# A change to a kernel

A Trainium2 kernel in Tile. Each change is traced through the code before it is run; then its result is given, and at the end why.

## The inputs

The reference program's inputs, by name, type and shape:

~~~text
x: float32 [64, 32, 256]
ctx_1024: float32 [64, 257, 128]
mask_BxS2_bf1: bool [64, 257]
L0_xattn_Wq: float32 [256, 2048]
L0_xattn_Wk: float32 [128, 1024]
L0_xattn_Wv: float32 [128, 1024]
L0_xattn_Wo: float32 [2048, 256]
L0_attn_Wqkv_w: float32 [768, 256]
L0_attn_Wqkv_b: float32 [768]
L0_attn_out_w: float32 [256, 256]
L0_attn_out_b: float32 [256]
L0_ffn_router_w: float32 [64, 256]
L0_ffn_w_gate: float32 [64, 256, 96]
L0_ffn_w_up: float32 [64, 256, 96]
L0_ffn_w_down: float32 [64, 96, 256]
L1_xattn_Wq: float32 [256, 2048]
L1_xattn_Wk: float32 [128, 2048]
L1_xattn_Wv: float32 [128, 2048]
L1_xattn_Wo: float32 [2048, 256]
L1_xattn_gq: float32 [128]
L1_xattn_gk: float32 [128]
L1_attn_wq_codes: float32 [256, 2048]
L1_attn_wq_scales: float32 [8, 2048]
L1_attn_bq: float32 [2048]
L1_attn_wk_codes: float32 [256, 2048]
L1_attn_wk_scales: float32 [8, 2048]
L1_attn_bk: float32 [2048]
L1_attn_wv_codes: float32 [256, 2048]
L1_attn_wv_scales: float32 [8, 2048]
L1_attn_bv: float32 [2048]
L1_attn_wo_codes: float32 [2048, 256]
L1_attn_wo_scales: float32 [64, 256]
L1_attn_bo: float32 [256]
L1_ffn_gate_w: float32 [256, 8]
L1_ffn_fc1_w: float32 [8, 256, 256]
L1_ffn_fc1_b: float32 [8, 256]
L1_ffn_fc2_w: float32 [8, 256, 256]
L1_ffn_fc2_b: float32 [8, 256]
L1_ffn_alpha: float32 [8]
~~~

## The kernel

This version passes the check below. Parts that the changes do not touch are left out, as marked.

~~~python
from contextlib import ExitStack
import concourse.bass as bass
import concourse.tile as tile
from concourse import mybir
from concourse.masks import make_identity
from concourse._compat import with_exitstack
F32 = mybir.dt.float32
FR = mybir.dt.float32r
I32 = mybir.dt.int32
U8 = mybir.dt.uint8
AF = mybir.ActivationFunctionType
ALU = mybir.AluOpType
AX = mybir.AxisListType
PSUM = bass.MemoryType.PSUM
DRAM = bass.MemoryType.DRAM
T, D, B, S = 2048, 256, 64, 32
KV, KVP, CD = 257, 258, 128
H, HD = 16, 128
NT = T // 128
GT = 2
NG = NT // GT
GN = GT * 128
BIG = 1e30
SCALE = float(1.0 / (HD ** 0.5))
EPS = 1e-5
QTB = 6
PB = 2
VOB = 1
HP = 3500
MORE = 2
BADE = "a"
WQ = lambda nc: nc.sync
DQ = lambda nc, k: nc.gpsimd if k == "vo" else nc.sync
GB = 10
GS = 4
XTB = 4
LN1 = 1
QNB = 2
PIPE = 3
UXB = 4
UIB = 4
UYB = 3
EHE = "a"
ELE = "v"
CCB = 4
NBE = lambda nc: nc.vector
TAGS = ("xp", "xq", "wd", "mw0", "mw", "mr", "mp0", "mpq", "mp")
BANKS0 = "aaabbccc"
BANKS1 = "ccqqaabb"
PN = "c"
ATB = 2
VOL = 2
KNB = 2
QTAG = "q"
PTAG = "q"
YTAG = "c"
XTAG = "c"
BANKSB = "ccabrkkk"
NORM = {"a": "avav", "d": "avav"}
KN_MODE = lambda n, q: "AAAAB"[(n * 4 + q) % 5]
REB = 3
BANKSE = "aacccfbb"
BANKSF = "ffggyyyy"
NF = 3
NR = 2
FPS = 2
GA = 6
C1 = (512, 256)
FILL0 = 5
FILLN = 12
RT = "f"
PFH = 2
PFT = 3
RTN = (1, 1, 1, 1)
E, F, CAP = 64, 96, 64
XW = D + 1 + E
TP = T + CAP
STAGES = ("L0_xattn", "L0_attn", "L0_ffn", "L1_xattn", "L1_attn", "L1_ffn")
class Tags:
    def __init__(self, k, es, name, bufs, side):
        self.k, self.es, self.name, self.bufs, self.side, self.pools = k, es, name, bufs, side, {}
    def tile(self, shape, dtype, name, tag=None, bufs=None):
        t = tag or name
        if t not in self.pools:
            self.pools[t] = self.k.pool(self.es, f"{self.name}_{t}", bufs or self.bufs, self.side)
        return self.pools[t].tile(shape, dtype, name=name, tag=t)
class K:
    def __init__(self, ctx, tc, io, out):
        self.ctx, self.tc, self.nc, self.io = ctx, tc, tc.nc, io
        nc = self.nc
        self.const = self.pool(ctx, "const", 1)
        self.dram = ctx.enter_context(tc.tile_pool(name="dram", bufs=1, space=DRAM))
        self.ln = self.pool(ctx, "ln", 2)
        self.ident = self.const.tile([128, 128], F32, name="ident")
        make_identity(nc, self.ident)
        self.mhalf = self.const.tile([128, 32], F32, name="mhalf")
        nc.gpsimd.memset(self.mhalf, -0.5)
        self.ccd = None
        self.slots()
        self.over = self.const.tile([1, 1], I32, name="over")
        self.xs = [io["x"]]
        for i, st in enumerate(STAGES):
            if st == "L0_ffn":
                if i:
                    self.xs[i] = self.x3[0][:T, :]
            self.xs.append(out if i == len(STAGES) - 1 else self.dram.tile([T, D], F32, name=f"x{i}"))
    def slots(self):
        nc = self.nc
        self.x3 = [self.dram.tile([2 * TP, D], F32, name=f"x3{k}") for k in range(2)]
        self.xbuf = self.dram.tile([1 + E * CAP, XW], F32, name="xbuf")
        self.xbuf1 = [self.dram.tile([1 + 8 * C1[h], D + 1], F32, name=f"xbuf1{h}") for h in range(2)]
        self.ybuf1 = [self.dram.tile([n * GN * 2, D], F32, name=f"ybuf1{h}") for h, n in enumerate((GA, NG - GA))]
    def empty(self, pool):
        nc = self.nc
        z = pool.tile([128, 1 + XW], F32, name="empty", bufs=1)
        nc.gpsimd.memset(z, 0.0)
        nc.gpsimd.memset(z[:, 0:1], 16384.0)
        nc.sync.dma_start(z[:, D + 1 : D + 2], self.io["rdum"])
        todo = []
        if "L0_ffn" in STAGES:
            todo += [(self.xbuf[1 + i * 128 : 1 + (i + 1) * 128, :], 1) for i in range(E * CAP // 128)]
            for k in range(2):
                for j in range(2):
                    todo += [(self.x3[k][j * TP + i : j * TP + min(i + 128, TP), :], 1) for i in range(0 if k or j else T, TP, 128)]
        if "L1_ffn" in STAGES:
            for b, a in zip(self.xbuf1, self.ybuf1):
                todo += [(b[1 + i : 129 + i, :], 0) for i in range(0, b.shape[0] - 1, 128)] + [(a[i : i + 128, :], 1) for i in range(0, a.shape[0], 128)]
        def fill(n, after=None):
            if after is not None and todo:
                nc.gpsimd.tensor_scalar(z[:, 1:2], after.bitcast(I32), 0.0, 0.0, ALU.mult, ALU.add)
            for _ in range(min(n, len(todo))):
                d, c = todo.pop(0)
                r, w = d.shape
                nc.sync.dma_start(d, z[:r, c : c + w])
        return fill
    def pool(self, es, name, bufs, side="left"):
        return es.enter_context(self.tc.tile_pool(name=name, bufs=bufs, side=side, reuse_waits="tile"))
    def tags(self, es, name, bufs, side="left"):
        return Tags(self, es, name, bufs, side) if name in TAGS else self.pool(es, name, bufs, side)
    def banks(self, es, name, tags):
        self.ps = {t: es.enter_context(self.tc.tile_pool(name=f"ps{name}{t}", bufs=tags.count(t), space=PSUM, reuse_waits="tile"))
                   for t in dict.fromkeys(tags)}
    def stage(self, nm):
        i = STAGES.index(nm)
        self.src, self.dst = self.xs[i], self.xs[i + 1]
    def load_x(self, g, nm):
        xt = self.ln.tile([128, GT, D], F32, name=f"xt_{nm}{g}", tag="xt", bufs=XTB)
        self.nc.sync.dma_start(xt, self.src[g * GN : (g + 1) * GN, :].rearrange("(t p) d -> p t d", p=128))
        return xt
    def store_x(self, t, x):
        self.nc.sync.dma_start(self.dst[t * 128 : (t + 1) * 128, :], x)
    def psum(self, name, tag):
        return self.ps[tag].tile([128, 512], F32, name=name, tag=tag)
    def mm3(self, out, lh, ll, rh, rl, start, stop):
        ps = [(lh, rh)] + ([(lh, rl)] if rl is not None else []) + ([(ll, rh)] if ll is not None else [])
        for k, (a, b) in enumerate(ps):
            self.nc.tensor.matmul(out, a, b, start=start and k == 0, stop=stop and k == len(ps) - 1)
    def mm3r(self, out, ks):
        n = len(ks)
        for k, (lh, ll, rh, rl) in enumerate(ks):
            self.nc.tensor.matmul(out, lh, rh, start=k == 0, stop=False)
            self.nc.tensor.matmul(out, ll, rh, start=False, stop=False)
        for k, (lh, ll, rh, rl) in enumerate(ks):
            self.nc.tensor.matmul(out, lh, rl, start=False, stop=k == n - 1)
    def gcopy(self, out, src):
        self.nc.gpsimd.tensor_scalar(out, src, 1.0, 0.0, ALU.mult, ALU.add)
    def split(self, hi, lo, src, he="a", le="v"):
        nc = self.nc
        if he == "a":
            nc.scalar.copy(hi, src)
        elif he == "v":
            nc.vector.tensor_copy(hi, src)
        else:
            self.gcopy(hi, src)
        e = nc.vector if le == "v" else nc.gpsimd
        e.tensor_tensor(lo, src, hi.bitcast(F32), ALU.subtract)
    def layernorm(self, xt, nm, xn):
        nc = self.nc
        st = self.ln.tile([128, GT, 6], F32, name=f"st_{nm}", tag="st")
        mv = self.ln.tile([128, GT, 2], F32, name=f"mv_{nm}", tag="mv")
        ve = self.ln.tile([128, GT], F32, name=f"ve_{nm}", tag="ve")
        rs = self.ln.tile([128, GT], F32, name=f"rs_{nm}", tag="rs")
        for i in range(GT):
            nc.vector.bn_stats(st[:, i, :], xt[:, i, :])
            nc.vector.bn_aggr(mv[:, i, :], st[:, i, :])
        nc.gpsimd.tensor_scalar(ve, mv[:, :, 1], 1.0, EPS, ALU.mult, ALU.add)
        nc.gpsimd.tensor_tensor(rs, ve, self.mhalf[:, :GT], ALU.pow)
        for i in range(GT):
            nc.vector.tensor_scalar(xn[:, i, :], xt[:, i, :], mv[:, i, 0:1], rs[:, i : i + 1], ALU.subtract, ALU.mult)
    def transposed(self, nm, xn, tag="c"):
        pt = self.psum(f"pT_{nm}", tag)
        p4 = pt.rearrange("p (c i t) -> p c i t", c=2, i=GT)
        for i in range(GT):
            for c in range(2):
                self.nc.tensor.transpose(p4[:, c, i, :], xn[:, i, c * 128 : (c + 1) * 128], self.ident)
        return pt.rearrange("p (c t) -> p c t", c=2)
    def layernorm_T(self, xt, nm, pool, bufs=1):
        return self.split_T(self.layernorm_of(xt, nm, pool, bufs), nm, pool, bufs)
    def layernorm_of(self, xt, nm, pool, bufs=1):
        xn = pool.tile([128, GT, D], F32, name=f"xn_{nm}", tag="xn", bufs=bufs)
        self.layernorm(xt, nm, xn)
        return xn
    def split_T(self, xn, nm, pool, bufs=1):
        xh = pool.tile([128, 2, GN], FR, name=f"xh_{nm}", tag="xh", bufs=bufs)
        xl = pool.tile([128, 2, GN], FR, name=f"xl_{nm}", tag="xl", bufs=bufs)
        self.split(xh, xl, self.transposed(nm, xn))
        return xh, xl
    def fold0(self, wp, fp):
        nc, io = self.nc, self.io
        wqk_h = wp.tile([128, 2, H, CD], FR, name="wqk_h")
        wqk_l = wp.tile([128, 2, H, CD], FR, name="wqk_l")
        for h4 in range(4):
            wq = fp.tile([128, 4, D], F32, name=f"f0wq{h4}", tag="f0wq")
            wk = fp.tile([128, 2, CD], F32, name=f"f0wk{h4}", tag="f0wk")
            nc.sync.dma_start(wq, io["L0_WqT"][:, h4 * 4 : h4 * 4 + 4, :])
            nc.sync.dma_start(wk, io["L0_WkT"][:, h4 * 2 : h4 * 2 + 2, :])
            for c in range(2):
                pt = self.psum(f"f0q{h4}{c}", "c")
                for j in range(4):
                    nc.tensor.matmul(pt[:, j * 128 : (j + 1) * 128], wq[:, j, c * 128 : (c + 1) * 128], wk[:, j // 2, :], start=True, stop=True)
                self.split(wqk_h[:, c, h4 * 4 : h4 * 4 + 4, :], wqk_l[:, c, h4 * 4 : h4 * 4 + 4, :],
                           pt.rearrange("p (h c) -> p h c", h=4))
        return wqk_h, wqk_l
    def fold_vo(self, nm, wp, fp, wv_of, wo, tag):
        nc, io = self.nc, self.io
        wvo = tuple(wp.tile([128, H, D], FR, name=f"wvo{nm}_{k}") for k in "hl")
        for h2 in range(8):
            sl = slice(h2 * 2, h2 * 2 + 2)
            o = fp.tile([128, 2, D], F32, name=f"fo{nm}{h2}", tag="fo")
            nc.sync.dma_start(o, io[wo][:, sl, :])
            v = wv_of(h2)
            pt = self.psum(f"f{nm}v{h2}", tag)
            for j in range(2):
                nc.tensor.matmul(pt[:, j * 256 : (j + 1) * 256], v[:, j % v.shape[1], :], o[:, j, :], start=True, stop=True)
            self.split(wvo[0][:, sl, :], wvo[1][:, sl, :], pt.rearrange("p (h c) -> p h c", h=2))
        return wvo
    def mask_bias(self, pool):
        nc = self.nc
        m8 = pool.tile([B, KV], U8, name="m8", bufs=1)
        mb = pool.tile([B, KV], F32, name="mb", bufs=1)
        self.mbias = self.dram.tile([B, KV], F32, name="mbias")
        nc.sync.dma_start(m8, self.io["mask"])
        nc.vector.tensor_scalar(mb, m8, BIG, -BIG, ALU.mult, ALU.add)
        nc.sync.dma_start(self.mbias, mb)
    def vo_last(self, nm, vos, pool, wvo_h, wvo_l, tag):
        nc, io = self.nc, self.io
        raw = pool.tile([128, 512], F32, name=f"cl{nm}", tag="sc")[:, :B]
        chl = pool.tile([128, 512], FR, name=f"clh{nm}", tag="sc")
        ch, cl = chl[:, :B], chl[:, B : 2 * B]
        nc.sync.dma_start(raw, io["ctxL"])
        self.split(ch, cl, raw, he="g", le="g")
        for h2 in range(8):
            vh = pool.tile([128, 512], FR, name=f"vlh{nm}{h2}", tag="hi")
            vl = pool.tile([128, 512], F32, name=f"vll{nm}{h2}", tag="co")
# ... lines 255 to 263 left out
    def xattn_setup(self):
        nc = self.nc
        self.pl = [self.const.tile([128, 48], F32, name=f"pl{i}") for i in range(2)]
        self.m_b = self.const.tile([48, 4], F32, name="m_b")
        nc.sync.dma_start(self.m_b, self.io["m_b"])
    def q_tiles(self, nm, g, f):
        return [tuple(self.xqt.tile([128, 4, 8, 32], FR, name=f"q{k}{nm}{g}{i}{f}", tag="qt" + k, bufs=QTB) for k in "hl")
                for i in range(GT)]
    def q_store(self, qt, h2, pt):
        src = pt.rearrange("p (h i b q) -> p i h b q", h=2, i=GT, b=4)
        for i in range(GT):
            hi, lo = (a[:, :, (h2 % 4) * 2 : (h2 % 4) * 2 + 2, :].rearrange("p b h q -> p h b q") for a in qt[h2 // 4][i])
            self.split(hi, lo, src[:, i])
# ... lines 277 to 290 left out
    def xattn_tile(self, nm, t, i, cur, nxt, wvo_h, wvo_l, vos, vol):
# ... lines 292 to 294 left out
        vo = late.tile([48, 4, D], FR, name=f"vo{nm}{t}", tag="vo", bufs=VOB)
# ... lines 296 to 299 left out
        ath = [late.tile([128, H // 2, 128], FR, name=f"ath{nm}{t}{f}", tag="ath", bufs=ATB) for f in range(2)]
        atl = [late.tile([128, H // 2, 128], FR, name=f"atl{nm}{t}{f}", tag="atl", bufs=ATB) for f in range(2)]
        pls = late.tile([128, 4, 4], F32, name=f"pls{nm}{t}", tag="pls", bufs=2)
        plh = late.tile([128, 4, 4], FR, name=f"plh{nm}{t}", tag="plh", bufs=2)
        for j in range(4):
            b = t * 4 + j
            cc = self.xcc.tile([128, 2 * KVP + 4 * CD], FR, name=f"cc{nm}{b}", tag="cc", bufs=CCB)
            cTh, cTl = (cc[:, k * KVP : (k + 1) * KVP] for k in range(2))
            cNh, cNl = (cc[:, 2 * KVP + k * 2 * CD : 2 * KVP + (k + 1) * 2 * CD].rearrange("p (k c) -> p k c", k=2) for k in range(2))
            if nm == "a" or not self.ccd:
                cT = pool.tile([128, KVP], F32, name=f"cT{nm}{b}", tag="cT", bufs=2)
                cN = pool.tile([128, 2, CD], F32, name=f"cN{nm}{b}", tag="cN", bufs=2)
# ... lines 312 to 319 left out
            P = late.tile([128, 4, KVP], F32, name=f"P{nm}{b}", tag="P", bufs=PB)
            mx = pool.tile([128, 4], F32, name=f"mx{nm}{b}", tag="mx", bufs=3)
            sm = pool.tile([128, 4], F32, name=f"sm{nm}{b}", tag="sm", bufs=3)
            rc = pool.tile([128, 4], F32, name=f"rc{nm}{b}", tag="rc", bufs=3)
# ... lines 324 to 340 left out
            for k in range(2):
                pth = late.tile([128, 512], FR, name=f"pth{nm}{b}{k}", tag="pth", bufs=2)
                ptl = late.tile([128, 512], FR, name=f"ptl{nm}{b}{k}", tag="ptl", bufs=2)
# ... lines 344 to 353 left out
            if nxt:
                nxt[1](i * 4 + j)
            for _ in range(VOL):
                next(vol, None)
        if not t:
# ... lines 359 to 367 left out
        pm = late.tile([48, 4, 4, 32], FR, name=f"pm{nm}{t}", tag="pm", bufs=1)
# ... lines 369 to 377 left out
    def L0_xattn(self):
        nc, tc = self.nc, self.tc
        self.stage("L0_xattn")
        self.ccd = [self.dram.tile([128, 2 * KVP + 4 * CD], F32, name=f"ccd{b}") for b in range(B)]
        with ExitStack() as es:
# ... lines 383 to 385 left out
            with ExitStack() as e2:
                fp = self.pool(e2, "f0", 2, "right")
                wqk_h, wqk_l = self.fold0(wq, fp)
                def wv_of(h2):
                    v = fp.tile([128, 1, CD], F32, name=f"f0wv{h2}", tag="f0wv")
                    nc.sync.dma_start(v, self.io["L0_WvT"][:, h2 : h2 + 1, :])
                    return v
# ... lines 393 to 397 left out
            def softmax(b):
                mb = self.xp.tile([128, KV], F32, name=f"mb0{b}", tag="mb", bufs=2)
                nc.sync.dma_start(mb, self.mbias[b : b + 1, :].broadcast_to([128, KV]))
                def f(ch, ps, P, mx, sm):
                    nc.vector.tensor_tensor_reduce(P, ps[:, :KV], mb, -SCALE, BIG / 128, ALU.add, ALU.min, accum_out=mx)
                    nc.scalar.activation(P, P, AF.Exp, bias=mx, scale=-1.0, accum_out=sm)
                return f
# ... lines 405 to 407 left out
                def step(h2):
                    if h2 % 4 == 0:
                        step.qt.append(self.q_tiles("a", g, h2 // 4))
                    pt = self.psum(f"q0{g}{h2}", "c")
                    for i in range(2):
                        for c in range(2):
                            self.mm3(pt[:, i * GN : (i + 1) * GN], wqk_h[:, c, h2 * 2 + i, :], wqk_l[:, c, h2 * 2 + i, :],
                                     xh[:, c, :], xl[:, c, :], c == 0, c == 1)
                    self.q_store(step.qt, h2, pt)
# ... lines 417 to 420 left out
            vos = self.dram.tile([B, 4, 3, 4 * D], F32, name="vosa")
# ... lines 422 to 424 left out
    def load_split(self, pool, tmp, nm, src, shape, he="g", le="g", parts=1, bufs=None, tag="ld_raw"):
        hi = pool.tile(shape, FR, name=nm + "_hi", tag=nm + "_hi", bufs=bufs)
        lo = pool.tile(shape, FR, name=nm + "_lo", tag=nm + "_lo", bufs=bufs)
        step = shape[1] // parts
        for p in range(parts):
            raw = tmp.tile([shape[0], step] + shape[2:], F32, name=f"{nm}_raw{p}", tag=tag)
            sl = slice(p * step, (p + 1) * step)
            self.nc.sync.dma_start(raw, src[:, sl, :])
            self.split(hi[:, sl, :], lo[:, sl, :], raw, he=he, le=le)
        return hi, lo
    def L0_attn(self, es):
        nc, tc, io = self.nc, self.tc, self.io
        AD = 16
        asc = float(1.0 / AD ** 0.5)
        if True:
# ... lines 440 to 445 left out
            bqk = wp.tile([128, 4], F32, name="bqk")
            bv = wp.tile([128, D], F32, name="bv0")
            bo = wp.tile([128, D], F32, name="bo0")
            mk = wp.tile([128, 8], F32, name="mk8")
            mv = wp.tile([128, 4], F32, name="mk4")
# ... lines 451 to 455 left out
            def group(g):
# ... lines 457 to 459 left out
                qk = ap.tile([128, 4, GN], F32, name=f"qk{g}", tag="qk")
# ... lines 461 to 468 left out
                for i in range(GT):
# ... lines 470 to 474 left out
                    v = ap.tile([128, D], F32, name=f"v{t}", tag="v")
                    nc.vector.tensor_tensor(v, pv[:, :D], bv, ALU.add)
                    vd = self.dram.tile([4, 32, D], F32, name=f"vd{t}", tag="vd", bufs=4)
                    nc.sync.dma_start(vd.rearrange("b k d -> (b k) d"), v)
                    vr = ap.tile([128, 4, D], F32, name=f"vr{t}", tag="vr")
                    for r in range(4):
                        nc.sync.dma_start(vr[r * 32 : (r + 1) * 32], vd.rearrange("b k d -> k b d"))
                    vb = ap.tile([128, 4, 4, 4, AD], F32, name=f"vb{t}", tag="vb")
# ... lines 483 to 486 left out
                    qb = ap.tile([128, 2, 4, 8, 32], F32, name=f"qb{t}", tag="qb")
# ... lines 488 to 500 left out
                    mx = ap.tile([128, 16], F32, name=f"amx{t}", tag="amx")
                    sm = ap.tile([128, 16], F32, name=f"asm{t}", tag="asm")
                    rc = ap.tile([128, 16], F32, name=f"arc{t}", tag="arc")
                    P = ap.tile([128, 16, 32], F32, name=f"aP{t}", tag="aP")
                    PT = ap.tile([128, 16, 32], F32, name=f"aPT{t}", tag="aPT")
# ... lines 506 to 520 left out
                    ah = ap.tile([128, 2, 128], FR, name=f"ah{t}", tag="ah")
                    al = ap.tile([128, 2, 128], FR, name=f"al{t}", tag="al")
# ... lines 523 to 531 left out
    def L0_router(self, es, keep):
        nc, tc, io = self.nc, self.tc, self.io
        BF = mybir.dt.bfloat16
        if True:
# ... lines 536 to 538 left out
            self.off = keep.tile([128, 1], F32, name="off")
            rtok = rp.tile([128, NT], F32, name="rtok0")
            nc.sync.dma_start(self.off, io["off"])
            nc.sync.dma_start(rtok, io["rtok0"])
            rw = rp.tile([128, 2, E], F32, name="rw")
            nc.sync.dma_start(rw, io["router_T"])
            ecol = rp.tile([128, E], F32, name="ecol")
            nc.sync.dma_start(ecol, io["ecol"].broadcast_to([128, E]))
            ut32 = rp.tile([128, 128], F32, name="ut32")
            nc.sync.dma_start(ut32, io["ut"])
            ut = rp.tile([128, 128], BF, name="ut")
            on = rp.tile([128, 128], BF, name="on")
            nc.vector.tensor_copy(ut, ut32)
            nc.gpsimd.memset(on, 1.0)
            M = rp.tile([128, NT, E], BF, name="M")
            def group(g, xt):
                X = r2.tile([128, GT, XW], F32, name=f"xn_c{g}", tag="xnf")
# ... lines 556 to 558 left out
                xT = r2.tile([128, 2, GN], F32, name=f"xT_c{g}", tag="xTf")
                nc.scalar.copy(xT, self.transposed(f"c{g}", xn, "r"))
                for i in range(GT):
# ... lines 562 to 565 left out
                    l8 = r2.tile([128, 8], F32, name=f"l8{t}", tag="l8")
                    nb = r2.tile([128, 1], F32, name=f"nb{t}", tag="nbr")
                    sm = r2.tile([128, 1], F32, name=f"rs{t}", tag="rsm")
                    s = r2.tile([128, E], F32, name=f"sc{t}", tag="scr")
                    s2 = r2.tile([128, E], F32, name=f"s2{t}", tag="s2r")
                    m8 = r2.tile([128, 8], F32, name=f"m8{t}", tag="m8r")
# ... lines 572 to 587 left out
                    V = r2.tile([128, E], F32, name=f"V{t}", tag="Vr")
                    pe = r2.tile([128, E], F32, name=f"pe{t}", tag="per")
                    d8 = r2.tile([128, 8], F32, name=f"d8{t}", tag="d8r")
                    si = r2.tile([128, 8], F32, name=f"si{t}", tag="sir")
                    sii = r2.tile([128, 8], I32, name=f"sii{t}", tag="siir")
# ... lines 593 to 605 left out
    def L0_experts(self, es):
        nc, tc, io = self.nc, self.tc, self.io
        xbuf = self.xbuf
        if True:
            r2 = self.tags(es, "re", REB, "right")
            for e4 in range(E // 4):
                wgu = r2.tile([128, 4, 2, 2 * F], F32, name=f"wgu{e4}", tag="wgu")
                wd = r2.tile([F, 4, D], F32, name=f"wd{e4}", tag="wd")
                nc.sync.dma_start(wgu, io["w_gu"][:, e4 * 4 : e4 * 4 + 4])
                nc.sync.dma_start(wd, io["w_down"][:, e4 * 4 : e4 * 4 + 4])
                xb = r2.tile([128, 2, XW], F32, name=f"xb{e4}", tag="xb")
                ri = r2.tile([128, 2], I32, name=f"ri{e4}", tag="ri")
                ws = r2.tile([128, 2], F32, name=f"ws{e4}", tag="ws")
# ... lines 619 to 624 left out
                yb = r2.tile([128, 2, D], F32, name=f"yb{e4}", tag="yb")
                xbT = r2.tile([128, 2, 2, 128], F32, name=f"xbT{e4}", tag="xbT")
# ... lines 627 to 638 left out
                hm = r2.tile([128, 2, F], F32, name=f"hm{e4}", tag="hm")
# ... lines 640 to 644 left out
                hT = r2.tile([F, 2, 128], F32, name=f"hT{e4}", tag="hT")
# ... lines 646 to 656 left out
    def L0_sum(self, pool, g):
        nc = self.nc
        xt = self.load_x(g, "c2")
        rows = lambda x, r0: x[r0 + g * GN : r0 + (g + 1) * GN, :].rearrange("(t p) d -> p t d", p=128)
        for k, src in enumerate((rows(self.x3[0], TP), rows(self.x3[1], 0), rows(self.x3[1], TP))):
            xb = pool.tile([128, GT, D], F32, name=f"xs{g}{k}", tag="xs")
            nc.sync.dma_start(xb, src)
            nc.gpsimd.tensor_tensor(xt, xt, xb, ALU.add)
        return xt
    def knorm(self, pool):
        nc, io = self.nc, self.io
        NB = (B * KV + 1023) // 1024
        self.knd = [self.dram.tile([H, 1024], F32, name=f"knd{i}") for i in range(NB)]
        eps = pool.tile([128, 1], F32, name="keps", bufs=1)
        nc.gpsimd.memset(eps, EPS)
        wh, wl = self.load_split(pool, pool, "L1_Wk", io["L1_Wk"], [128, 4, 512], parts=4, bufs=1, tag="kr")
        KB = 6
        for nb in range(NB):
            n0 = nb * 1024
            nk = min(1024, B * KV - n0)
            if nb % KB == 0:
                kb = min(KB, NB - nb)
                ssa = pool.tile([128, KB, H, 8], F32, name=f"kss{nb}", tag="kss", bufs=2)
# ... lines 680 to 682 left out
            for hf in range(2):
# ... lines 684 to 686 left out
                raw = pool.tile([128, 512], F32, name=f"kr{nb}{hf}", tag="kr")
                ch = pool.tile([128, 512], FR, name=f"kh{nb}{hf}", tag="kh")
                cl = pool.tile([128, 512], FR, name=f"kl{nb}{hf}", tag="kl")
                nc.sync.dma_start(raw[:, :w], io["ctxT"][:, n0 + hf * 512 : n0 + hf * 512 + w])
                self.split(ch[:, :w], cl[:, :w], raw[:, :w], he="g", le="g")
                for n in range((w + 127) // 128):
                    m = min(128, w - n * 128)
                    sl = slice(n * 128, n * 128 + m)
                    for q in range(4):
                        pk = self.psum(f"pk{nb}{hf}{n}{q}", "k")
                        self.mm3(pk[:m], ch[:, sl], cl[:, sl], wh[:, q, :], wl[:, q, :], True, True)
                        sq = pool.tile([128, 512], F32, name=f"sq{nb}{hf}{n}{q}", tag="sq", bufs=3)
# ... lines 699 to 712 left out
            if nb % KB == kb - 1:
# ... lines 714 to 716 left out
                for k in range(kb):
                    pt = self.psum(f"pkt{nb}{k}", "k")
                    nc.tensor.transpose(pt[:, :128], ssa[:, k].rearrange("p h n -> p (h n)"), self.ident)
                    kt = pool.tile([128, 128], F32, name=f"kt{nb}{k}", tag="kt")
                    nc.vector.tensor_copy(kt, pt[:, :128])
                    nc.sync.dma_start(self.knd[nb - kb + 1 + k].rearrange("h (n k) -> (h n) k", n=8), kt)
    def fold1(self, wk, w1, fp):
        nc, io = self.nc, self.io
        self.wk1 = (wk.tile([128, H, CD], FR, name="wk1_h"), wk.tile([128, H, CD], FR, name="wk1_l"))
        self.wq1 = self.dram.tile([8, 128, 2, 2, 256], F32, name="wq1")
        gg = w1.tile([128, 2], F32, name="gg")
        nc.sync.dma_start(gg, io["L1_g"])
        nc.vector.tensor_tensor(gg[:, 0:1], gg[:, 0:1], gg[:, 1:2], ALU.mult)
        for h2 in range(8):
            sl = slice(h2 * 2, h2 * 2 + 2)
            qr = fp.tile([128, 2, 256], F32, name=f"qr1{h2}", tag="qr1")
            qs = fp.tile([128, 2, 2, 256], F32, name=f"qs1{h2}", tag="qs1")
# ... lines 734 to 736 left out
            kr = fp.tile([128, 2, CD], F32, name=f"kr1{h2}", tag="kr1")
# ... lines 738 to 740 left out
        def wv_of(h2):
            v = fp.tile([128, 2, CD], F32, name=f"f1wv{h2}", tag="f1wv")
            nc.sync.dma_start(v, io["L1_WvT"][:, h2 * 2 : h2 * 2 + 2, :])
            return v
        self.wvo1 = self.fold_vo("1", w1, fp, wv_of, "L1_Wo", "r")
        self.vos1 = self.dram.tile([B, 4, 3, 4 * D], F32, name="vosd")
        for _ in self.vo_last("d", self.vos1, fp, *self.wvo1, "r"):
            pass
    def L1_xattn(self, source):
        nc, tc, io = self.nc, self.tc, self.io
        self.stage("L1_xattn")
        with ExitStack() as es:
# ... lines 753 to 759 left out
            ones = xp.tile([128, 2], F32, name="ones", bufs=1)
            nc.gpsimd.memset(ones, 1.0)
            wkh, wkl = self.wk1
            def softmax_of(qn):
                def softmax(b):
                    kn = self.xlate.tile([128, 4, KVP], F32, name=f"kn{b}", tag="kn", bufs=KNB)
# ... lines 766 to 774 left out
                    def f(ch, ps, P, mx, sm):
                        nc.vector.tensor_tensor_reduce(P, ps[:, :KV], kn[:, ch, :KV], qn[:, ch, b % 8 : b % 8 + 1], -BIG, ALU.mult, ALU.max,
                                                       accum_out=mx)
                        nb = xp.tile([128, 1], F32, name=f"nb1{b}{ch}", tag="nb", bufs=4)
                        NBE(nc).tensor_scalar(nb, mx, -1.0, 0.0, ALU.mult, ALU.add)
                        nc.scalar.activation(P, P, AF.Exp, bias=nb, accum_out=sm)
# ... lines 781 to 785 left out
            def prep(g):
                xt = xts.pop(g)
                xh, xl = self.layernorm_T(xt, f"d{g}", xe, LN1)
                qn = xp.tile([128, 4, 8], F32, name=f"qn{g}", tag="qn")
                def step(h2):
# ... lines 791 to 794 left out
                    wq = xe.tile([128, 2, 2, 256], FR, name=f"wq{g}{h2}", tag="wq")
# ... lines 796 to 801 left out
                    qh = xe.tile([128, 2, GN], FR, name=f"qnh{g}{h2}", tag="qnh", bufs=QNB)
                    ql = xe.tile([128, 2, GN], FR, name=f"qnl{g}{h2}", tag="qnl", bufs=QNB)
                    sq = xe.tile([128, 8, 2, 32], F32, name=f"sq1{g}{h2}", tag="sq1", bufs=QNB)
# ... lines 805 to 821 left out
    def L1_attn_weights(self, pool):
        nc, io = self.nc, self.io
        self.wd = {(nm, h4): self.dram.tile([128, 2, 512], F32, name=f"wd{nm}{h4}") for nm in "qkvo" for h4 in range(4)}
        bad = pool.tile([128, 32], F32, name="bad", bufs=1)
        n = 0
        for h4 in range(4):
            for nm in "qkvo":
                for c in range(2):
                    co = pool.tile([128, 512], F32, name=f"co{nm}{h4}{c}", tag="co")
                    sc = pool.tile([128, 512], F32, name=f"sc{nm}{h4}{c}", tag="sc")
                    hi = pool.tile([128, 512], FR, name=f"hi{nm}{h4}{c}", tag="hi")
# ... lines 833 to 851 left out
        b1 = pool.tile([128, 1], F32, name="bad1", bufs=1)
        on = pool.tile([128, 1], F32, name="bado", bufs=1)
# ... lines 854 to 858 left out
        self.inexact = self.const.tile([1, 1], F32, name="inexact")
        nc.vector.tensor_copy(self.inexact, pt[0:1, 0:1])
    def L1_attn(self, exact, ffn=None, fill=iter(())):
        nc, tc, io = self.nc, self.tc, self.io
        self.stage("L1_attn")
        with ExitStack() as es:
# ... lines 865 to 872 left out
            bb = wq.tile([128, 2, H], F32, name="bb")
# ... lines 874 to 877 left out
            for h4 in range(4):
                for nm in "qkvo":
                    if nm == "o":
                        bv.append((wp if h4 else wq).tile([128, 512], F32, name=f"bv1{h4}"))
                        nc.sync.dma_start(bv[h4], io["L1a_bv"][:, h4 * 512 : (h4 + 1) * 512].broadcast_to([128, 512]))
                    src = self.wd[nm, h4]
                    hi = (wq if h4 == 0 and nm != "o" else wp).tile([128, 2, 512], FR, name=f"m{nm}h{h4}")
# ... lines 885 to 887 left out
                    else:
                        lo = wp.tile([128, 2, 512], FR, name=f"m{nm}l{h4}")
                        co = ap.tile([128, 2, 512], F32, name=f"mco{nm}{h4}", tag="co")
# ... lines 891 to 895 left out
            bo = a0.tile([128, D], F32, name="bo1", bufs=1)
            nc.sync.dma_start(bo, io["L1a_bo"].broadcast_to([128, D]))
            rg = self.L1_router(wp, rp) if ffn else None
            PTb = [wp.tile([128, GT, 4, 4, 32], F32, name=f"PTb{i}") for i in range(2)]
# ... lines 900 to 903 left out
            for g in range(NG):
# ... lines 905 to 909 left out
                for h4 in range(4):
# ... lines 911 to 916 left out
                    for r, nm in enumerate("qk"):
                        wh, wl = W[nm, h4]
                        t = aq.tile([128, 4, GN], F32, name=f"m{nm}{g}{h4}", tag=f"m{nm}T")
# ... lines 920 to 929 left out
                    v = ap.tile([128, GT, 512], F32, name=f"mv{g}{h4}", tag="mvv")
# ... lines 931 to 948 left out
                    mx = ap.tile([128, 8], F32, name=f"mmx{g}{h4}", tag="mmx")
                    sm = ap.tile([128, 8], F32, name=f"msm{g}{h4}", tag="msm")
                    P = a0.tile([128, 8, 32], F32, name=f"mP{g}{h4}", tag="mP")
                    PT = a0.tile([128, GT, 4, 32], F32, name=f"mPT{g}{h4}", tag="mPT")
# ... lines 953 to 964 left out
                    for i in range(GT):
# ... lines 966 to 969 left out
                        ah = ap.tile([128, 4, 128], FR, name=f"mah{g}{h4}{i}", tag="mah")
                        al = ap.tile([128, 4, 128], FR, name=f"mal{g}{h4}{i}", tag="mal")
# ... lines 972 to 988 left out
    def L1_router(self, wp, ap):
        nc, tc, io = self.nc, self.tc, self.io
        BF = mybir.dt.bfloat16
        NE = 8
        gw = wp.tile([128, 2, NE], F32, name="gw")
        al = wp.tile([128, NE], F32, name="al8")
        ecol = wp.tile([128, 2, NE], F32, name="ecol1")
        rtok = wp.tile([128, NT, 2], F32, name="rtok")
        ut32 = wp.tile([128, 128], F32, name="ut132")
        ut = wp.tile([128, 128], BF, name="ut1")
        on = wp.tile([128, 128], BF, name="on1")
        M = wp.tile([128, NT, NE], BF, name="M1")
        ov = wp.tile([1, 2, NE], F32, name="ov")
# ... lines 1002 to 1008 left out
        def group(g, xt):
            X = ap.tile([128, GT, 2, D + 1], F32, name=f"X{g}", tag="X1")
# ... lines 1011 to 1014 left out
            xT = ap.tile([128, 2, GN], F32, name=f"xT_f{g}", tag="xTf", bufs=1)
            nc.scalar.copy(xT, self.transposed(f"f{g}", X[:, :, 0, 1:], RT))
            for i in range(GT):
# ... lines 1018 to 1024 left out
                m8 = ap.tile([128, 8], F32, name=f"gm{t}", tag="gm")
                nb = ap.tile([128, 1], F32, name=f"gn{t}", tag="gn")
                sm = ap.tile([128, 1], F32, name=f"gz{t}", tag="gz")
                s = ap.tile([128, NE], F32, name=f"gs{t}", tag="gs")
                s2 = ap.tile([128, NE], F32, name=f"gt{t}", tag="gt")
                w = ap.tile([128, NE], F32, name=f"gw{t}", tag="gw")
# ... lines 1031 to 1046 left out
                V = ap.tile([128, NE], F32, name=f"gV{t}", tag="gV")
                pe = ap.tile([128, NE], F32, name=f"ge{t}", tag="ge")
                d8 = ap.tile([128, 8], F32, name=f"gd{t}", tag="gd")
                si = ap.tile([128, 2], F32, name=f"gi{t}", tag="gi")
                sii = ap.tile([128, 2], I32, name=f"gii{t}", tag="gii")
# ... lines 1052 to 1065 left out
                if t == u1 - 1:
# ... lines 1067 to 1070 left out
                    if hf:
                        os_ = wp.tile([1, 1], F32, name="os")
# ... lines 1073 to 1075 left out
    def expert_weights(self, e, pool, tmp, tag, bufs, he="g", le="g"):
        nc, io = self.nc, self.io
        raw = tmp.tile([128, 4, D], F32, name=f"er{tag}{e}", tag="eraw")
        wh = pool.tile([128, 4, D], FR, name=f"eh{tag}{e}", tag="eh" + tag, bufs=bufs)
        wl = pool.tile([128, 4, D], FR, name=f"el{tag}{e}", tag="el" + tag, bufs=bufs)
        b2 = pool.tile([128, D], F32, name=f"eb{tag}{e}", tag="eb" + tag, bufs=bufs)
# ... lines 1082 to 1088 left out
    def expert(self, hf, e, W, up, tags, uxb=None):
        nc, tc = self.nc, self.tc
        wh, wl, b2 = W() if callable(W) else W
        C = C1[hf]
        N, NM = C // 128, max(C1) // 128
        nm = f"{hf}{e}"
        xb = up.tile([128, NM, D + 1], F32, name=f"ux{nm}", tag="ux", bufs=uxb)[:, :N]
        nc.sync.dma_start(xb, self.xbuf1[hf][1 + e * C : 1 + (e + 1) * C, :].rearrange("(n p) d -> p n d", p=128))
        ri = up.tile([128, NM], I32, name=f"ui{nm}", tag="ui", bufs=uxb and UIB)[:, :N]
        nc.vector.tensor_copy(ri, xb[:, :, 0])
        xh = up.tile([128, 2, NM * 128], FR, name=f"uh{nm}", tag="uh")[:, :, :C]
        xl = up.tile([128, 2, NM * 128], FR, name=f"ul{nm}", tag="ul")[:, :, :C]
# ... lines 1101 to 1107 left out
        hf_ = up.tile([128, 2, NM * 128], F32, name=f"uf{nm}", tag="uf")[:, :, :C]
        hh = up.tile([128, 2, NM * 128], FR, name=f"uhh{nm}", tag="uhh")[:, :, :C]
        hl = up.tile([128, 2, NM * 128], FR, name=f"uhl{nm}", tag="uhl")[:, :, :C]
# ... lines 1111 to 1119 left out
        y = up.tile([128, NM, D], F32, name=f"uy{nm}", tag="uy", bufs=uxb and UYB)[:, :N]
# ... lines 1121 to 1137 left out
    def L1_combine(self, up, g):
        nc = self.nc
        hf, r0 = g // GA, g % GA * GN * 2
        xt = self.load_x(g, "g")
        Y = up.tile([128, GT, 2, D], F32, name=f"Y{g}", tag="Y")
        q = (nc.sync, nc.scalar)
        q[g % 2 if g >= GA else 0].dma_start(Y, self.ybuf1[hf][r0 : r0 + GN * 2, :].rearrange("(i p k) d -> p i k d", i=GT, k=2))
        for i in range(GT):
            t = g * GT + i
            for k in range(2):
                nc.vector.scalar_tensor_tensor(xt[:, i, :], Y[:, i, k, :], self.w2[:, t, k : k + 1], xt[:, i, :], ALU.mult, ALU.add)
            q[(g + i) % 2 if g >= GA else 0].dma_start(self.dst[t * 128 : (t + 1) * 128, :], xt[:, i, :])
    def L1_attn_ffn(self):
        nc, io = self.nc, self.io
        NE = 8
        with ExitStack() as es:
            kp = self.pool(es, "fk", 1, "right")
            self.w2 = kp.tile([128, NT, 2], F32, name="w2")
            self.b1 = kp.tile([128, NE, 2], F32, name="b1")
            nc.sync.dma_start(self.b1, io["fc1_b"])
            nf, nr = NF, NR
            W = {}
            fp = self.pool(es, "fu", 1, "right")
            def fill():
                for e in range(nr):
                    W[e] = self.expert_weights(e, kp, fp, "r", nr)
                    yield
                while self.group <= GA:
                    yield
                for e in range(NE - nf, NE):
                    yield from self.expert(0, e, lambda e=e: self.expert_weights(e, fp, fp, "s", 1), fp, "fff")
# ... lines 1169 to 1171 left out
            with ExitStack() as e2:
# ... lines 1173 to 1179 left out
                def weights(e):
                    if e not in W:
                        W[e] = self.expert_weights(e, wp, tmp, f"p{e}", 1, he=EHE, le=ELE)
                    return W[e]
                last = iter(())
                for hf, e in order + [(2, 0)]:
                    if hf < 2:
                        cur = self.expert(hf, e, lambda e=e: weights(e), up, "fgy", UXB)
                        for _ in range(PIPE):
                            next(cur)
# ... lines 1190 to 1196 left out
    def L1_ffn(self):
        nc, tc, io = self.nc, self.tc, self.io
        NE = 8
        self.stage("L1_ffn")
        with ExitStack() as es:
# ... lines 1202 to 1206 left out
            gw = wp.tile([128, 2, NE], F32, name="gw")
            b1 = wp.tile([128, NE, 2], F32, name="b1")
            b2 = wp.tile([NE, D], F32, name="b2")
            al = wp.tile([128, NE], F32, name="al8")
# ... lines 1211 to 1214 left out
            for g in range(NG):
                xn = ap.tile([128, GT, D], F32, name=f"xn_f{g}", tag="xnf")
# ... lines 1217 to 1219 left out
                xT = ap.tile([128, 2, GN], F32, name=f"xT_f{g}", tag="xTf")
                xh = ap.tile([128, 2, GN], FR, name=f"xh_f{g}", tag="xhf")
                xl = ap.tile([128, 2, GN], FR, name=f"xl_f{g}", tag="xlf")
                nc.scalar.copy(xT, pT)
                self.split(xh, xl, xT, he="g", le="v")
                cb = ap.tile([128, GT, NE], F32, name=f"cb{g}", tag="cb")
                for i in range(GT):
# ... lines 1227 to 1230 left out
                    m8 = ap.tile([128, 8], F32, name=f"gm{t}", tag="gm")
                    nb = ap.tile([128, 1], F32, name=f"gn{t}", tag="gn")
                    s = ap.tile([128, NE], F32, name=f"gs{t}", tag="gs")
                    s2 = ap.tile([128, NE], F32, name=f"gt{t}", tag="gt")
# ... lines 1235 to 1250 left out
                    cT = ap.tile([NE, 128], F32, name=f"gcT{t}", tag="gcT")
# ... lines 1252 to 1255 left out
                for e in range(NE):
# ... lines 1257 to 1261 left out
                    hf = ap.tile([128, 2, GN], F32, name=f"hf{g}{e}", tag="hf")
                    hh = ap.tile([128, 2, GN], FR, name=f"hh{g}{e}", tag="hh")
                    hl = ap.tile([128, 2, GN], FR, name=f"hl{g}{e}", tag="hl")
# ... lines 1265 to 1344 left out
        def source(g):
            self.stage("L1_xattn")
            if ffn:
                self.src = self.x3[0][:T, :]
            r = self.L0_sum(gp, g) if ffn else self.load_x(g, "d")
            if xattn:
                self.stage("L1_xattn")
            return r
        return source
@with_exitstack
def kern(ctx: ExitStack, tc: tile.TileContext, io, out):
    K(ctx, tc, io, out).run()
# ... lines 1357 to 1410 left out
def build(arrays):
    import concourse.bacc as bacc
    nc = bacc.Bacc("TRN2", target_bir_lowering=False, num_devices=1)
    io = {k: nc.dram_tensor(f"in_{k}_dram", a.shape, mybir.dt.from_np(a.dtype), kind="ExternalInput").ap()
          for k, a in arrays.items()}
    out = nc.dram_tensor("out_0_dram", (B, S, D), F32, kind="ExternalOutput").ap()
    with tile.TileContext(nc, schedule_with_timeline_sim=True) as tc:
        kern(tc, io, out.rearrange("b s d -> (b s) d"))
    return nc
def kernel(**inputs):
    import numpy as np
    from concourse.bass_utils import run_bass_kernel_spmd
    arrays = layout({k: np.asarray(v) for k, v in inputs.items()})
    nc = build(arrays)
    r = run_bass_kernel_spmd(nc, [{f"in_{k}_dram": a for k, a in arrays.items()}], core_ids=[0])
    return r.results[0]["out_0_dram"]
~~~

## The check

Each version is built for the chip and then run in the instruction-level simulator with its race detector on. The run must end, and the outputs must be finite and agree with the reference within bounds. A version can fail by a data race, a semaphore race, a deadlock, NaN or inf, wrong values, a read of memory that it has not written, or a refusal by the build. The simulator fills memory that was never written with NaN and refuses most reads of bytes that still belong to an earlier tile. Tile gives a tile its slot at its first write; tiles of one tag take their slots in the order in which the code first writes them, while other ready work may be reordered; a deadlock over slots is found when the kernel is built. The race detector takes semaphore waits and drains, with what follows from them, as order. Queue order serves between TensorE's matmuls and transposes, except in the row-tile case below; on another engine it does not order a compute instruction's write after an earlier compute instruction's read, whatever the distance. It also counts as data races, when nothing orders them, two engines on one PSUM bank and 32-partition quadrant, reads included; two matmuls from different row tiles of one tiling mode into one bank and quadrant; and two Pool instructions in which different Q7 cores both read or both write the same 16 partitions, the cores being counted from each operand's start partition. A wait on an engine's compute instruction covers its earlier compute instructions. Most reads of SBUF or PSUM bytes last written under another tensor's name are refused, padding included.

## Change 1, to the kernel above

~~~diff
--- before.py
+++ after.py
@@ -37,7 +37,7 @@
 LN1 = 1
 QNB = 2
 PIPE = 3
-UXB = 4
+UXB = 3
 UIB = 4
 UYB = 3
 EHE = "a"
@@ -49,7 +49,7 @@
 BANKS1 = "ccqqaabb"
 PN = "c"
 ATB = 2
-VOL = 2
+VOL = 1
 KNB = 2
 QTAG = "q"
 PTAG = "q"
~~~

### Trace

1. Diff, in order.
 - `UXB = 4` becomes `UXB = 3`. It is passed as `uxb` by `self.expert(hf, e, ..., up, "fgy", UXB)` and sets `bufs=uxb` of tag "ux". `bufs=uxb and UIB` and `bufs=uxb and UYB` also test it.
 - `VOL = 2` becomes `VOL = 1`. It is the trip count of `for _ in range(VOL): next(vol, None)` in `xattn_tile`. It touches the pace of `vo_last`, with tags "sc", "hi", "co", a PSUM tag and the DRAM tensor `vos`.

2. UXB, shapes and other tags. `xb = up.tile([128, NM, D + 1], ...)` has NM = 512 // 128 = 4, so one slot holds 4 * 257 * 4 = 4112 bytes per partition. One slot fewer lowers the space. 3 is truthy, so "ui" keeps 4 slots and "uy" keeps 3. No operand changes.

3. UXB, lifetimes. Could an expert wait for a slot whose reader is coded later? The loop is `cur = self.expert(...)`, then `for _ in range(PIPE): next(cur)`, with `last` as the other generator name; the lines that finish `last` are partly left out. The names show two generators, the current one and the previous one.
 - First trip: expert 0 takes slot 0, with no predecessor.
 - Second trip: expert 1 takes slot 1 while expert 0 may still be unfinished.
 - Third and fourth trips: expert 2 takes slot 2, and expert 3 takes slot 0 again, after expert 0.
 Two live experts need at most two slots; three exist.

4. UXB, what keeps a slot live. The printed reads are `nc.vector.tensor_copy(ri, xb[:, :, 0])` and the reads that build `xh`, `xl` (left out). "uh" and "ul" have no `bufs=uxb`, so their depth is unchanged. The row indices survive in `ri`, not in `xb`. The fill path calls `expert` with `uxb=None`, and its pool `fp` has bufs 1; there the same body runs with one "ux" slot, so an expert does not itself need two. Tile generates the wait on the old readers before the DMA into the reused slot, for `self.pool` tiles as for others. No cycle appears.

5. VOL, counting. `xattn_tile` runs `for j in range(4)`, so tile t advances `vol` 4 * VOL times. Before the change that was 8 in tile 0; `vo_last` has `for h2 in range(8)`. Now tile 0 advances it 4 times. If each yield stands for one h2 (the yield is among the lines left out), h2 = 0..3 are emitted in tile 0's loop and h2 = 4..7 are not.

6. VOL, the reader. Does `vo` read rows of `vos` that no instruction has yet written? `vos` is [B, 4, 3, 4 * D], and `vo = late.tile([48, 4, D], ...)` needs all sixteen heads of its batches. At t = 0 the read therefore needs all eight h2 trips. If it were coded after only four, DRAM never written would be read, giving NaN or a refusal.

7. VOL, closing evidence. Directly after the j loop stands `if not t:`, a branch for tile 0 only; its body is left out. `next(vol, None)` tolerates an exhausted generator, so advances beyond the end are harmless and the count need not be exact. A tile-0 branch at that place fits finishing `vol` and then loading `vo`, but no printed line proves it. The load of `vo` in the lines after its `tile()` call is also left out. This suspicion stays open rather than established.

8. VOL, the L1 call. `for _ in self.vo_last("d", self.vos1, fp, *self.wvo1, "r"): pass` drains the generator fully in `fold1`. So the "d" path does not depend on VOL for its `vos1` contents.

9. VOL, slots. `raw` and `chl` both take tag "sc", and `chl` lives through all h2 trips. With a slower pace it lives longer within tile 0. "hi" and "co" are per trip, written in code order as before. The other printed user of these tags is `L1_attn_weights`; its place relative to `vo_last` is left out. `nxt[1](i * 4 + j)` runs the query `step`, which uses tags "qt" and PSUM "c", not "sc". No printed line places an "sc" write between the slower trips. PSUM order moves, but Tile serialises engines on a bank.

10. Weighing. UXB closes on two generators against three slots and on the fill path's single slot. The riskiest access is the tile-0 read of `vos` with h2 = 4..7 pending; `if not t:` is the line that would close it, though its body is unseen. No certain fault follows from the printed lines. The forecast is a pass, with a read of unwritten `vos` as the runner-up.

Verdict before the run: it passes the check (chance of passing: 77 in 100).

### Result

The version produced NaN or inf.

~~~text
NonfiniteError: vosa_331 has 24576 nan elements, 50%
~~~

## Trying a fix

Step 6 found this fault. `vosa` is the "a" path's `vos`; one tile's four batches hold 4 * 4 * 3 * 1024 = 49152 elements, and the 24576 NaN are half. That matches step 5's four unemitted h2 trips, set off by `VOL = 1`.

~~~diff
--- before.py
+++ after.py
@@ -357,4 +357,6 @@
                 next(vol, None)
         if not t:
+            for _ in range(8 - 4 * VOL):
+                next(vol, None)
             DQ(nc, "vo").dma_start(vo.bitcast(F32).rearrange("r h d -> r (h d)"), vos[t * 4 : t * 4 + 4].rearrange("b c r n -> (b c r) n"))
         self.gcopy(plh, pls)
~~~

Tile 0 again makes eight advances in all, four in its loop and four at the head of `if not t:`, likely before the load of `vo`. Both changed constants stay. No tile is added. The main risks are a load placed earlier than supposed, a slot order upset by emitting h2 = 4..7 together, or a second fault from `UXB = 3`. The exact half of NaN, which fits a read after four advances, outweighs these. Chance of passing: 88 in 100.

The patched version passed the check.

The pass confirms that topping tile 0 up to eight advances is enough, and `UXB = 3` passes with it. The patch cures the fault: the missing writes now precede their reader in the code. It gives up part of the slower pace, since tile 0's last four advances come together. The load is left out of the kernel above, but the patch's diff prints it as the first line of the `if not t:` branch, so the four advances do come before it. The patched version was not run on a chip.

## Why change 1 failed

The deciding rule is from the code: a generator must have emitted its writes before their reader is coded, since otherwise Tile has no earlier write for the load to wait on. Before the change, 4 * 2 calls matched `range(8)` exactly. The `yield` of `vo_last` is left out; that one advance stands for one h2 trip is inferred, and the exact half of NaN and the passing patch fit it.

A chip would be harmed: the code places half the writes after the load, so it would take whatever that DRAM held (not run).

The trace in hindsight. Step 7 went wrong, and step 10 rested on it. Step 6 had asked the right question and even named NaN. Step 7 then said that advances beyond the end are harmless "and the count need not be exact". `next(vol, None)` forgives only a surplus; it does nothing for a shortfall. The step also offered `if not t:` as a place that finishes `vol`, while granting that no printed line proves it; the run shows that the missing trips were not emitted before the load. Step 9's "it lives longer within tile 0" stopped too early: with four trips still to come after the load, `chl` has to live past it.

Step 5's own numbers pointed the other way: the old count just sufficed, with nothing to spare. By contrast, `fold1` prints its explicit drain, `for _ in self.vo_last(...): pass`.

Step 3 took "expert 0" as the first trip, though the definition of `order` is not printed. Its verdict on `UXB` stands, since the patched version keeps `UXB = 3`. The runner-up in step 10 was the real fault; the patched version does not have it.

To carry over. When a change slows a generator that is stepped inside a loop, multiply the steps by the trips before its first reader and compare with the trips whose writes that reader needs; here it needs all eight. A default in `next(g, None)` covers too many steps, never too few.
